# A change to a kernel

A Trainium2 kernel in raw Bass. Each change is traced through the code before it is run; then its result is given, and at the end why.

## The inputs

From the reference program:

~~~python
kernel_name = 'mk_gnn_resnorm_d1_gnn_r8_4d5555'
~~~

The reference program's inputs, by name, type and shape:

~~~text
x: float32 [12500, 128]
src: int32 [200000]
dst: int32 [200000]
edge_type_9: int32 [200000]
L0_gnn_W_msg: float32 [128, 128]
L0_gnn_b_msg: float32 [128]
L0_gnn_edge_embed: float32 [9, 128]
L0_gnn_W_ih: float32 [384, 128]
L0_gnn_W_hh: float32 [384, 128]
L0_gnn_b_ih: float32 [384]
L0_gnn_b_hh: float32 [384]
~~~

## The kernel

This version passes the check below.

~~~python
import math
import concourse.bass as bass
from concourse import mybir
from contextlib import ExitStack
N, H, E, NT = 12500, 128, 200000, 9
P = 128
G = 4
TILES = 1564
T0 = 504
NG = TILES - T0
GROUPS = NG // G
EP = TILES * P
W = 96
D = 15
NB = 3
DB = D // NB
HI = 98
TAIL = N - (HI - 1) * P
BC = DB * HI
RING = 23
KB = 4
ROUNDS = TILES // RING
GP = 384
DP = 512
BN = 256
LOW0 = 4 * BN
CB0 = 6
DCAP = BN * CB0
R = 13 * BN
NBLK = (N + BN - 1) // BN
ACC = N + 100
DUMP = N
EPS = 1e-5
MARGIN = 130.0
PARTS = 4
XU = 4
UNITS = -(-HI // XU)
PRE = 10
PER = 3
Z0 = 3
SETTLED = 8
LEAD = 5
REST = 4
AHEAD = 3
SWITCH = 18
STEPS = (2, 3)
SHIFT = 3
DW = DCAP + D + 1
XS = 3 * HI * H // 2
F32 = mybir.dt.float32
BF16 = mybir.dt.bfloat16
F16 = mybir.dt.float16
I32 = mybir.dt.int32
U16 = mybir.dt.uint16
ALU = mybir.AluOpType
ACT = mybir.ActivationFunctionType
AX = mybir.AxisListType.X
ET = mybir.EngineType
def place(rank):
    return N * (rank / E) ** 2
def width(g):
    r = min(E, T0 * P + 512 * (g + 1))
    nodes = 512 * 2.0 * N * r / (E * E)
    return min(W, 4 * math.ceil((nodes + 7.0 * math.sqrt(512.0) * nodes / 512 + 4) / 4))
def dense_groups():
    out, t = [], 0
    while t < T0:
        best = 1
        for k in (2, 3, 4, 5, 6, 8, 12, 16):
            r = (t + k) * P
            per_node = E * E / (2.0 * N * r)
            if place(r) - place(t * P) + 5.5 * math.sqrt(P * k) / per_node + 1 <= D - 1:
                best = k
        best = min(best, T0 - t)
        out.append((t, best))
        t += best
    while len(out) % 4:
        i = max(range(len(out)), key=lambda j: out[j][1])
        t, k = out[i]
        out[i:i + 1] = [(t, k - k // 2), (t + k - k // 2, k // 2)]
    return out
DG = dense_groups()
QUADS = len(DG) // 4
def runs():
    out = []
    for j, (t, k) in enumerate(DG):
        if out and out[-1][2] == k:
            out[-1][3] += 1
        else:
            out.append([j, t, k, 1])
    return out
STAGES = ("hh", "ms", "ih", "rz", "t2", "th", "yt", "turn", "bn", "sd", "ln")
SLOTS = (("hh", "ms"), ("ih", "rz"), (), ("t2", "th", "zero"), ("yt",), (), ("turn",), ("bn", "sd"), ("ln",))
def dense_units():
    units = []
    for q in range(QUADS + 1):
        for s in range(4):
            if q < QUADS:
                t, k = DG[4 * q + s]
                units += [(0.63, ("B", 4 * q + s, e)) for e in range(t, t + k)]
            if q:
                units.append((1.84, ("F", q - 1, s)))
        if q:
            units.append((0.0, ("A", q - 1)))
    return units
def schedule():
    units = dense_units()
    cost = {"hh": 3.1, "ih": 1.4, "turn": 0.3}
    total = sum(w for w, _ in units) + 4.8 * (NBLK - REST // 3) + 0.5 * (GROUPS - REST - LEAD)
    items, lb, ub, lbd, low, clear, lowd = [], [], [], [], LOW0, LOW0 + Z0 * BN, 0
    first, second, main = list(range(LOW0 // BN)), list(range(LOW0 // BN, CB0)), list(range(CB0, NBLK))
    done, spent, active, late, added = 0, 0.0, [], None, 0
    def pick(g, top):
        if first and (added == QUADS or place(DG[4 * added][0] * P) - MARGIN >= BN * (first[0] + 1)):
            return first.pop(0)
        if late is not None and second:
            return second.pop(0)
        if main and (g >= GROUPS or top - MARGIN >= BN * (main[0] + 1)):
            return main.pop(0)
        return None
    def step(g, top):
        nonlocal done, low, lowd, clear
        out = []
        for a in list(active):
            slot = a.pop(0)
            for it in slot:
                if it[0] == "zero":
                    clear = max(clear, BN * (it[2] + 1) + R)
            out += slot
            if not a:
                active.remove(a)
        if late is None:
            free = not active
        else:
            free = len(active) < 2 and (not active or len(SLOTS) - len(active[-1]) >= SHIFT - 1)
        b = pick(g, top) if free else None
        if b is not None:
            slots = [[(s, done, b) for s in slot if s != "zero" or b >= CB0] for slot in SLOTS]
            if b >= CB0:
                low = BN * (b + 1)
                if b == CB0:
                    slots[0].insert(0, ("merge",))
                elif (BN * b - LOW0) % R == 0:
                    slots[0].insert(0, ("wrap", b))
            elif b < LOW0 // BN:
                lowd = BN * (b + 1)
            done += 1
            active.append(slots)
        return out
    x = PRE
    for g in range(GROUPS):
        ub.append(float(clear - W))
        top = place(min(E, T0 * P + 512 * (g + 1)))
        assert top + MARGIN < clear - W
        chunks = [[("G", g)]]
        for _ in range(PER):
            if x < UNITS + 2:
                chunks.append([("X", x)])
                x += 1
        if Z0 <= g - SETTLED + Z0 < R // BN:
            chunks.append([("clear", g - SETTLED + Z0)])
            clear = LOW0 + BN * (g - SETTLED + Z0 + 1)
        if not units and late is None and low > DCAP:
            late = done
        n = STEPS[late is not None]
        outs = [step(g, place(T0 * P + 512 * g)) for _ in range(n)]
        lb.append(float(low))
        spent += sum(cost.get(it[0], 0.0) for out in outs for it in out) + (0.5 if g >= LEAD else 0.0)
        while units and g >= LEAD and spent <= total * (g - LEAD) / (GROUPS - REST - LEAD):
            w, u = units.pop(0)
            spent += w
            chunks.append([u])
            if u[0] == "A":
                lbd += 4 * [float(lowd)]
                added += 1
        chunks[min(1, len(chunks) - 1)].append(("GA", g))
        for c in range(n):
            chunks[max(min(1, len(chunks) - 1), (len(chunks) * c) // n)].extend(outs[c])
        for c in chunks:
            items += c
    assert not units and late is not None and x == UNITS + 2
    items.append(("end",))
    while active or first or second or main:
        items += step(GROUPS, N)
    return items, lb, ub, late, lbd
ITEMS, LB, UB, LATE, LBD = schedule()
WG = [width(g) for g in range(GROUPS)]
ORDER = [it[2] for it in ITEMS if it[0] == "hh"]
def updates_before():
    n, start, out = 0, 0, {}
    for it in ITEMS:
        if it[0] in ("G", "end"):
            start = n
        if it[0] == "hh":
            out[("sums", it[1])] = start
        out[it] = n
        if it[0] in ("merge", "wrap"):
            start = n + 2
        n += {"GA": 1, "A": 8, "zero": 1, "clear": 1, "merge": 2, "wrap": 2}.get(it[0], 0)
    return out
BEFORE = updates_before()
def wing(i, slow):
    return 0 if slow or i < LATE else (i - LATE + 1) % 2
def before(i, slow):
    j = i - 1
    while j >= 0 and wing(j, slow) != wing(i, slow):
        j -= 1
    return j + 1
def gnn_kernel(nc, x, xT, srcT, dstT, dstG, dstD, dstE, typT, low, wmT, bmsg, emb, wihT, whhT, bih, bhh, out):
    ctx = ExitStack()
    with ctx:
        def sb(name, shape, dt=F32):
            return ctx.enter_context(nc.sbuf_tensor(name, shape, dt))
        def pb(name, shape):
            return ctx.enter_context(nc.psum_tensor(name, shape, F32))
        def sem(name):
            return ctx.enter_context(nc.semaphore(name))
        mem = sb("mem", [P, XS + 2 * (R + W) + 2 * DW])
        xs = mem[:, 0:XS].bitcast(BF16).rearrange("p (h c f) -> p h c f", c=3, h=HI)
        ring = mem[:, XS:XS + 2 * (R + W)].rearrange("p (a n) -> p a n", a=2)
        den = mem[:, XS + 2 * (R + W):XS + 2 * (R + W) + 2 * DW].rearrange("p (a n) -> p a n", a=2)
        whole = mem[:, 0:2 * ACC].rearrange("p (a n) -> p a n", a=2)
        bbufs = sb("bbufs", [P, 2, HI * 4 * D], F16)
        Bb = [bbufs[:, k, :].rearrange("p (h d) -> p h d", h=HI) for k in range(2)]
        bbuf = bbufs[:, :, :].rearrange("p a n -> p (a n)").bitcast(F32)
        x1 = ring[:, 0, R - 4 * XU * H:R].rearrange("p (c n) -> p c n", c=4)
        gI = bbuf[:, 0:1536].bitcast(I32).rearrange("p (j e) -> p j e", j=3)
        dstI = bbuf[:, 1536:1536 + TILES].bitcast(I32)
        typI = bbuf[:, 3100:3100 + TILES].bitcast(I32)
        hiI = bbuf[:, 4664:4664 + T0].bitcast(I32)
        loI = bbuf[:, 4664 + T0:4664 + 2 * T0].bitcast(I32)
        idx = sb("idx", [P, TILES], I32)
        rel = sb("rel", [P, GROUPS, G], F16)
        key = sb("key", [P, T0], F16)
        lo = sb("lo", [P, T0], F16)
        dre = sb("dre", [P, T0], F16)
        typ = sb("typ", [P, TILES], F16)
        gbI = sb("gbI", [1, GROUPS], I32)
        dbI = sb("dbI", [1, len(DG)], I32)
        chk = bbuf[0:1, 0:3 * GROUPS + 3 * len(DG)]
        vi = sb("vi", [1, 8])
        flag = sb("flag", [1, 1], I32)
        dbase = sb("dbase", [P, len(DG)])
        dmax = sb("dmax", [1, len(DG)])
        iota = sb("iota", [P, D * HI], F16)
        iotaF = sb("iotaF", [P, W])
        ident = sb("ident", [P, P])
        nid = sb("nid", [P, P], BF16)
        xg = sb("xg", [P, RING, 3 * H], BF16)
        ohs = sb("ohs", [P, AHEAD, G * W])
        lbF = ohs[0:1, :, :].rearrange("p a w -> p (a w)")[:, 0:3 * GROUPS + len(DG)]
        tohb = sb("tohb", [P, AHEAD, G, NT], BF16)
        ohk = sb("ohk", [P, KB, D * HI], BF16)
        ohl = sb("ohl", [P, KB, P], BF16)
        ohd = sb("ohd", [P, 2, 4, D], BF16)
        tohd = sb("tohd", [P, 2, 4, NT], BF16)
        tohs = sb("tohs", [P, NT])
        spare = sb("spare", [P, 1])
        mm = sb("mm", [P, 2, 3])
        md = sb("md", [P, 2, 4])
        cb = sb("cb", [NT, 2, 4 * D])
        wm = sb("wm", [P, H])
        em = sb("em", [NT, H])
        bmb = sb("bmb", [NT, H])
        wih = sb("wih", [P, 3 * H])
        whh = sb("whh", [P, 3 * H])
        bi = sb("bi", [P, 3])
        bh = sb("bh", [P, 3])
        bs = sb("bs", [P, 2])
        eps = sb("eps", [P, 1])
        xb = sb("xb", [P, 2, BN])
        arena = sb("arena", [P, 8 * BN])
        temps = [arena[:, 0:6 * BN], mem[:, 0:6 * BN]]
        rzs = [a[:, 0:2 * BN].rearrange("p (a n) -> p a n", a=2) for a in temps]
        tns = [a[:, 2 * BN:5 * BN].rearrange("p (a n) -> p a n", a=3) for a in temps]
        yTs = [a[:, 5 * BN:6 * BN] for a in temps]
        yo = arena[:, 6 * BN:8 * BN].rearrange("p (a s h) -> p a s h", a=2, s=2)
        gm = arena[:, 0:2 * GP].rearrange("p (a g) -> p a g", a=2)
        dm = arena[:, 768:768 + 2 * DP].rearrange("p (a g) -> p a g", a=2)
        dI = ohk[:, :, :].rearrange("p k n -> p (k n)")[:, 0:2 * DP].bitcast(I32).rearrange("p (j e) -> p j e", j=4)
        st = sb("st", [P, 2, 6])
        mv = sb("mv", [P, 2, 2])
        rs = sb("rs", [P, 2])
        sd = sb("sd", [P, 2])
        x_d = nc.dram_tensor("x_split", (N, 3 * H), BF16, kind="Internal").ap()
        g_d = nc.dram_tensor("g_scratch", (2 * GP,), F32, kind="Internal").ap()
        d_d = nc.dram_tensor("d_scratch", (2 * DP,), F32, kind="Internal").ap()
        psb = pb("psb", [P, NB, 512])
        psf = pb("psf", [P, 512])
        psg = pb("psg", [P, 512])
        pA = pb("pA", [P, 512])
        pB = pb("pB", [P, 512])
        pC = pb("pC", [P, 512])
        xbank = [pA[:, :], pB[:, :], pC[:, :], psf[:, :]]
        banks = [(pA[:, :], pB[:, :], pC[:, :]), (psb[:, 0, :], psb[:, 1, :], psb[:, 2, :])]
        g2 = psg[:, 0:2 * W].rearrange("p (a w) -> p a w", a=2)
        g2s = psg[:, 0:2 * P].rearrange("p (a w) -> p a w", a=2)
        names = ("s_idx s_gl s_dl s_dt s_tl s_lb s_w s_io s_id s_d s_mg s_md s_sg s_sd2 s_bg s_bd2 s_fl "
                 "s_used s_oh s_grp s_acc s_ok  s_kd s_bd s_eb s_fd s_toh s_tr s_sl s_main "
                 "s_pm s_ms s_hh s_pg s_rz s_t2 s_n s_y s_pt s_mv s_sd s_ln s_xc s_p1 s_xe s_p2 s_xl s_xw s_nid").split()
        S = {n: sem(n) for n in names}
        s_g = [sem(f"s_g{i}") for i in range(RING)]
        s_xd = [sem(f"s_xd{i}") for i in range(4)]
        s_x = [sem(f"s_x{i}") for i in range(2)]
        s_o = [sem(f"s_o{i}") for i in range(2)]
        def xg32(slot):
            return xg[:, slot, 0:2 * H].bitcast(F32)
        def onehots(g):
            w = WG[g]
            f = ohs[:, g % AHEAD, 0:G * w]
            halves = f.bitcast(BF16).rearrange("p (g w k) -> p g w k", g=G, k=2)
            return f.rearrange("p (g w) -> p g w", g=G), halves[:, :, :, 1]
        def unit(u):
            return u * XU, min((u + 1) * XU, HI)
        def size(b):
            n = min(BN, N - b * BN)
            return b * BN, n, n // 2
        def read_flag(engine):
            return nc.values_load(flag[0:1, 0:1], engines=[engine], min_val=0, max_val=4 * GP,
                                  skip_runtime_bounds_check_because="a count of violated conditions")
        def store(sp, i):
            n0, n, q = size(ORDER[i])
            sp.wait_ge(S["s_ln"], i + 1)
            sp.dma_start(out[n0:n0 + n, :].rearrange("(p s) h -> p (s h)", s=2),
                         yo[0:q, i % 2, :, :].rearrange("p s h -> p (s h)")).then_inc(s_o[i % 2], 16)
        block = ctx.enter_context(nc.Block())
        @block.sync
        def _(sp):
            sp.dma_start(gI[:, :, :], dstG).then_inc(S["s_gl"], 16)
            sp.dma_start(dstI, dstT).then_inc(S["s_dt"], 16)
            sp.dma_start(typI, typT).then_inc(S["s_tl"], 16)
            sp.dma_start(lbF, low).then_inc(S["s_lb"], 16)
            def load_x(u):
                if u >= 4:
                    sp.wait_ge(S["s_p1"], u - 3)
                h0, h1 = unit(u)
                full = min(h1, HI - 1)
                sp.dma_start(x1[:, u % 4, 0:(full - h0) * H].rearrange("p (h f) -> p h f", f=H),
                             x[h0 * P:full * P, :].rearrange("(h p) f -> p h f", p=P)).then_inc(s_xd[u % 4], 16)
                if full < h1:
                    sp.dma_start(x1[0:TAIL, u % 4, (full - h0) * H:(h1 - h0) * H],
                                 x[full * P:N, :]).then_inc(s_xd[u % 4], 16)
            for u in range(4):
                load_x(u)
            sp.wait_ge(S["s_mg"], 1)
            sp.dma_start(g_d.rearrange("(a p j) -> p a j", a=2, j=3), mm[:, :, :]).then_inc(S["s_sg"], 16)
            sp.wait_ge(S["s_sg"], 16)
            sp.dma_start(gm.rearrange("p a g -> p (a g)"), g_d.partition_broadcast(P)).then_inc(S["s_bg"], 16)
            sp.wait_ge(S["s_md"], 1)
            sp.dma_start(d_d.rearrange("(a p j) -> p a j", a=2, j=4), md[:, :, :]).then_inc(S["s_sd2"], 16)
            sp.wait_ge(S["s_sd2"], 16)
            sp.dma_start(dm.rearrange("p a g -> p (a g)"), d_d.partition_broadcast(P)).then_inc(S["s_bd2"], 16)
            for u in range(4, PRE):
                load_x(u)
            sp.wait_ge(S["s_fl"], 1)
            bad = read_flag(ET.SP)
            def split_out(u):
                h0, h1 = unit(u)
                full = min(h1, HI - 1)
                sp.wait_ge(S["s_xl"], u + 1)
                sp.dma_start(x_d[h0 * P:full * P, :].rearrange("(h p) f -> p h f", p=P),
                             xs[:, h0:full, :, :].rearrange("p h c f -> p h (c f)")).then_inc(S["s_xw"], 16)
                if full < h1:
                    sp.dma_start(x_d[full * P:N, :],
                                 xs[0:TAIL, full, :, :].rearrange("p c f -> p (c f)")).then_inc(S["s_xw"], 16)
            with sp.If(bad == 0):
                for u in range(UNITS + 5):
                    if PRE <= u < UNITS:
                        load_x(u)
                    if u >= 5:
                        split_out(u - 5)
            for i, b in enumerate(ORDER):
                n0, n, q = size(b)
                if i >= 2:
                    sp.wait_ge(S["s_y"], i - 1)
                sp.dma_start(xb[:, i % 2, 0:n], xT[:, n0:n0 + n]).then_inc(s_x[i % 2], 16)
                if i >= 2:
                    store(sp, i - 2)
            for i in range(NBLK - 2, NBLK):
                store(sp, i)
            for j in range(2):
                sp.wait_ge(s_o[j], 16 * len(ORDER[j::2]))
        @block.gpsimd
        def _(pool):
            pool.iota(iota[:, :], [[1, D * HI]], base=0, channel_multiplier=0,
                      allow_small_or_imprecise_dtypes=True).then_inc(S["s_io"], 1)
            pool.iota(iotaF[:, :], [[1, W]], base=0, channel_multiplier=0,
                      allow_small_or_imprecise_dtypes=True).then_inc(S["s_io"], 1)
            pool.memset(ident[:, :], 0.0).then_inc(S["s_id"], 1)
            pool.wait_ge(S["s_id"], 1)
            pool.affine_select(out=ident[:, :], in_=ident[:, :], compare_op=ALU.not_equal, fill=1.0,
                               base=0, pattern=[[-1, P]], channel_multiplier=1).then_inc(S["s_id"], 1)
            pool.wait_ge(S["s_idx"], 16)
            def gather(p, split):
                if p >= RING:
                    pool.wait_ge(S["s_used"], p - RING + 1)
                pool.indirect_dma_start(
                    out=xg[:, p % RING, :] if split else xg32(p % RING), out_offset=None, in_=x_d if split else x,
                    in_offset=bass.IndirectOffsetOnAxis(ap=idx[:, p:p + 1], axis=0),
                ).then_inc(s_g[p % RING], 16)
            for p in range(SWITCH * G):
                gather(p, False)
            pool.wait_ge(S["s_fl"], 1)
            bad = read_flag(ET.Pool)
            with pool.If(bad == 0):
                pool.wait_ge(S["s_xw"], 16 * (UNITS + 1))
                for p in range(SWITCH * G, NG):
                    gather(p, True)
            with pool.Else():
                for p in range(SWITCH * G, TILES):
                    gather(p, False)
        @block.vector
        def _(v):
            cnt = [0]
            def link(ins):
                cnt[0] += 1
                ins.then_inc(S["s_d"], 1)
                v.wait_ge(S["s_d"], cnt[0])
            def more(ins):
                cnt[0] += 1
                ins.then_inc(S["s_d"], 1)
            def settle():
                v.wait_ge(S["s_d"], cnt[0])
            v.wait_ge(S["s_id"], 2)
            v.tensor_scalar(nid[:, :], ident[:, :], -1.0, None, ALU.mult).then_inc(S["s_nid"], 1)
            v.wait_ge(S["s_gl"], 16)
            v.tensor_reduce(mm[:, 0, :], gI, AX, ALU.min)
            v.tensor_reduce(mm[:, 1, :], gI, AX, ALU.max).then_inc(S["s_mg"], 1)
            v.wait_ge(S["s_dl"], 16)
            v.tensor_reduce(md[:, 0, :], dI, AX, ALU.min)
            v.tensor_reduce(md[:, 1, :], dI, AX, ALU.max).then_inc(S["s_md"], 1)
            more(v.memset(den[:, :, :], 0.0))
            more(v.memset(ring[:, :, 0:Z0 * BN], 0.0))
            more(v.memset(ring[:, :, R:R + W], 0.0))
            more(v.memset(psg[:, 0:2 * P], 0.0))
            more(v.memset(eps[:, :], EPS))
            v.wait_ge(S["s_tl"], 16)
            more(v.tensor_copy(typ[:, :], typI))
            v.wait_ge(S["s_dt"], 16)
            v.wait_ge(S["s_bg"], 16)
            more(v.tensor_tensor(rel[:, :, :], dstI[:, 0:NG].rearrange("p (g t) -> p g t", t=G),
                                 gm[:, 0, 0:GROUPS].unsqueeze(2).to_broadcast([P, GROUPS, G]), ALU.subtract))
            v.wait_ge(S["s_lb"], 16)
            g0 = gm[0:1, 0, 0:GROUPS]
            nd = len(DG)
            def part(t, k, n):
                return t[:, k * GROUPS:k * GROUPS + n]
            more(v.tensor_tensor(part(chk, 0, GROUPS), gm[0:1, 1, 0:GROUPS], g0, ALU.subtract))
            more(v.tensor_tensor(part(chk, 1, GROUPS), part(lbF, 0, GROUPS), g0, ALU.is_gt))
            more(v.tensor_tensor(part(chk, 2, GROUPS), part(lbF, 1, GROUPS), g0, ALU.is_lt))
            v.wait_ge(S["s_bd2"], 16)
            for j, t, k, n in runs():
                more(v.tensor_reduce(dbase[:, j:j + n],
                                     dm[:, 0, t:t + n * k].rearrange("p (n k) -> p n k", k=k), AX, ALU.min))
                more(v.tensor_reduce(dmax[:, j:j + n],
                                     dm[0:1, 1, t:t + n * k].rearrange("p (n k) -> p n k", k=k), AX, ALU.max))
            settle()
            c1, c2, c3 = (chk[:, 3 * GROUPS + k * nd:3 * GROUPS + (k + 1) * nd] for k in range(3))
            more(v.tensor_tensor(part(chk, 0, GROUPS), part(chk, 0, GROUPS), part(lbF, 2, GROUPS), ALU.is_ge))
            more(v.tensor_scalar(c1, dmax[:, :], float(DCAP), None, ALU.is_ge))
            more(v.tensor_tensor(c3, part(lbF, 3, nd), dbase[0:1, :], ALU.is_gt))
            link(v.tensor_tensor(c2, dmax[:, :], dbase[0:1, :], ALU.subtract))
            link(v.tensor_scalar(c2, c2, float(D), None, ALU.is_ge))
            link(v.tensor_reduce(vi[:, 0:1], chk, AX, ALU.add))
            v.tensor_copy(flag[:, :], vi[:, 0:1]).then_inc(S["s_fl"], 1)
            v.wait_ge(S["s_idx"], 16)
            more(v.tensor_scalar(hiI, idx[:, NG:TILES], 7, None, ALU.arith_shift_right))
            more(v.tensor_scalar(loI, idx[:, NG:TILES], P - 1, None, ALU.bitwise_and))
            more(v.tensor_copy(dbI[:, :], dbase[0:1, :]))
            for j, t, k, n in runs():
                more(v.tensor_tensor(dre[:, t:t + n * k].rearrange("p (n k) -> p n k", k=k),
                                     dstI[:, NG + t:NG + t + n * k].rearrange("p (n k) -> p n k", k=k),
                                     dbase[:, j:j + n].unsqueeze(2).to_broadcast([P, n, k]), ALU.subtract))
            over = chk[:, 0:GROUPS]
            for _ in range((N - LOW0) // R):
                link(v.tensor_scalar(over, g0, float(LOW0 + R), float(R), ALU.is_ge, ALU.mult))
                link(v.tensor_tensor(g0, g0, over, ALU.subtract))
            more(v.tensor_scalar(gbI[:, :], g0, float(LOW0), None, ALU.subtract))
            more(v.tensor_copy(lo[:, :], loI))
            more(v.scalar_tensor_tensor(out=key[:, :], in0=dre[:, :], scalar=float(HI), in1=hiI,
                                        op0=ALU.mult, op1=ALU.add))
            v.wait_ge(S["s_w"], 16 * 7)
            more(v.tensor_tensor(em[:, :], em[:, :], bmb[:, :], ALU.add))
            link(v.tensor_tensor(bs[:, :], bi[:, 0:2], bh[:, 0:2], ALU.add))
            v.wait_ge(S["s_io"], 2)
            v.wait_ge(S["s_fl"], 1)
            bad = read_flag(ET.DVE)
            def final(kind, i, b, slow, seen):
                n0, n, q = size(b)
                k = wing(i, slow)
                _, pB, pC = banks[k]
                r = rzs[k][:, :, 0:n]
                yT = yTs[k]
                o = (n0 - LOW0) % R
                t = tns[k][:, :, 0:n]
                xx = xb[:, i % 2, 0:n]
                if kind == "t2":
                    v.wait_ge(S["s_rz"], 2 * i + 2)
                    v.wait_ge(S["s_pg"], i + 1)
                    link(v.scalar_tensor_tensor(out=t[:, 0, :], in0=pB[:, 0:n], scalar=bh[:, 2:3],
                                                in1=r[:, 0, :], op0=ALU.add, op1=ALU.mult))
                    v.tensor_tensor(t[:, 1, :], t[:, 0, :], pB[:, BN:BN + n], ALU.add).then_inc(S["s_t2"], 1)
                elif kind == "yt":
                    v.wait_ge(S["s_n"], i + 1)
                    more(v.tensor_tensor(t[:, 0, :], xx, t[:, 2, :], ALU.subtract))
                    more(v.tensor_tensor(t[:, 1, :], xx, t[:, 2, :], ALU.add))
                    v.wait_ge(S["s_d"], cnt[0] - 1)
                    link(v.tensor_tensor(t[:, 0, :], t[:, 0, :], r[:, 1, :], ALU.mult))
                    v.wait_ge(S["s_pg"], i + 1)
                    v.tensor_tensor(yT[:, 0:n], t[:, 0, :], t[:, 1, :], ALU.add).then_inc(S["s_y"], 1)
                elif kind == "bn":
                    v.wait_ge(S["s_pt"], i + 1)
                    for s in range(2):
                        more(v.bn_stats(st[0:q, s, :], pC[0:q, BN + s * H:BN + (s + 1) * H]))
                    for s in range(2):
                        v.wait_ge(S["s_d"], cnt[0] - 1 + s)
                        ins = v.bn_aggr(mv[0:q, s, :], st[0:q, s, :])
                    ins.then_inc(S["s_mv"], 1)
                elif kind == "ln":
                    v.wait_ge(S["s_sd"], i + 1)
                    if i >= 2:
                        v.wait_ge(s_o[i % 2], 16 * (i // 2))
                    link(v.reciprocal(rs[0:q, :], sd[0:q, :]))
                    for s in range(2):
                        ins = v.tensor_scalar(yo[0:q, i % 2, s, :], pC[0:q, BN + s * H:BN + (s + 1) * H],
                                              mv[0:q, s, 0:1], rs[0:q, s:s + 1], ALU.subtract, ALU.mult)
                    ins.then_inc(S["s_ln"], 1)
                    v.wait_ge(S["s_ln"], i + 1)
                elif kind == "zero":
                    v.wait_ge(S["s_pm"], i + 1)
                    v.wait_ge(S["s_acc"], seen)
                    v.memset(ring[:, :, o:o + n], 0.0).then_inc(S["s_acc"], 1)
            linked = cnt[0]
            with v.If(bad == 0):
                settle()
                regs = {}
                def prepare(it):
                    if it[0] == "G":
                        g = it[1]
                        b, w = g % AHEAD, WG[g]
                        if g >= AHEAD:
                            v.wait_ge(S["s_grp"], g - AHEAD + 1)
                        v.tensor_tensor(onehots(g)[0], rel[:, g, :].unsqueeze(2).to_broadcast([P, G, w]),
                                        iotaF[:, 0:w].unsqueeze(1).to_broadcast([P, G, w]), ALU.is_equal)
                        v.tensor_tensor(tohb[:, b, :, :],
                                        typ[:, g * G:g * G + G].unsqueeze(2).to_broadcast([P, G, NT]),
                                        iotaF[:, 0:NT].unsqueeze(1).to_broadcast([P, G, NT]),
                                        ALU.is_equal).then_inc(S["s_oh"], 1)
                    elif it[0] == "B":
                        _, j, e = it
                        b = e % KB
                        if e >= KB:
                            v.wait_ge(S["s_kd"], e - KB + 1)
                        if e % 4 == 0:
                            m = e // 4 % 2
                            v.tensor_tensor(ohd[:, m, :, :], dre[:, e:e + 4].unsqueeze(2).to_broadcast([P, 4, D]),
                                            iota[:, 0:D].unsqueeze(1).to_broadcast([P, 4, D]), ALU.is_equal)
                            v.tensor_tensor(tohd[:, m, :, :],
                                            typ[:, NG + e:NG + e + 4].unsqueeze(2).to_broadcast([P, 4, NT]),
                                            iota[:, 0:NT].unsqueeze(1).to_broadcast([P, 4, NT]), ALU.is_equal)
                        v.tensor_scalar(ohl[:, b, :], iota[:, 0:P], lo[:, e:e + 1], None, ALU.is_equal)
                        v.tensor_scalar(ohk[:, b, :], iota[:, :], key[:, e:e + 1], None,
                                        ALU.is_equal).then_inc(S["s_ok"], 1)
                def load_bases(table, at, k, hi):
                    _, vals = nc.values_load_multi_w_load_instructions(
                        table[0:1, at:at + k], engines=[ET.DVE], min_val=0, max_val=hi,
                        skip_runtime_bounds_check_because="the least destination of a group is a node")
                    return vals
                def consume(it):
                    seen = BEFORE[it]
                    if it[0] == "GA":
                        g = it[1]
                        if g % 4 == 0:
                            for j, q in enumerate(load_bases(gbI, g, min(4, GROUPS - g), R - 1)):
                                regs[g + j] = q
                        v.wait_ge(S["s_grp"], g + 1)
                        if seen:
                            v.wait_ge(S["s_acc"], seen)
                        d = ring[:, :, bass.ds(regs[g], WG[g])]
                        v.tensor_tensor(d, d, g2[:, :, 0:WG[g]], ALU.add).then_inc(S["s_acc"], 1)
                    elif it[0] == "clear":
                        if it[1] == Z0:
                            v.wait_ge(S["s_p1"], UNITS)
                        o = it[1] * BN
                        v.memset(ring[:, :, o:o + BN], 0.0).then_inc(S["s_acc"], 1)
                    elif it[0] == "merge":
                        v.wait_ge(S["s_acc"], seen)
                        m = den[:, :, LOW0:DCAP]
                        v.tensor_tensor(m, m, ring[:, :, 0:DCAP - LOW0], ALU.add).then_inc(S["s_acc"], 1)
                        v.wait_ge(S["s_acc"], seen + 1)
                        v.memset(ring[:, :, 0:DCAP - LOW0], 0.0).then_inc(S["s_acc"], 1)
                    elif it[0] == "wrap":
                        v.wait_ge(S["s_acc"], seen)
                        m = ring[:, :, 0:W]
                        v.tensor_tensor(m, m, ring[:, :, R:R + W], ALU.add).then_inc(S["s_acc"], 1)
                        v.wait_ge(S["s_acc"], seen + 1)
                        v.memset(ring[:, :, R:R + W], 0.0).then_inc(S["s_acc"], 1)
                    elif it[0] == "A":
                        q = it[1]
                        bases = load_bases(dbI, 4 * q, 4, DCAP - 1)
                        v.wait_ge(S["s_fd"], q + 1)
                        for s in range(4):
                            v.wait_ge(S["s_acc"], seen + max(0, 2 * s - 1))
                            d = den[:, 0, bass.ds(bases[s], D)]
                            v.tensor_tensor(d, d, psf[:, s * D:(s + 1) * D], ALU.add).then_inc(S["s_acc"], 1)
                            if s:
                                v.wait_ge(S["s_acc"], seen + 2 * s)
                            c = den[0:NT, 1, bass.ds(bases[s], D)]
                            v.tensor_tensor(c, c, cb[:, q % 2, s * D:(s + 1) * D], ALU.add).then_inc(S["s_acc"], 1)
                    elif it[0] in STAGES or it[0] == "zero":
                        final(*it, False, seen)
                ahead = {None: [("G", 0)]}
                for kind, back in (("G", AHEAD - 1), ("B", KB - 1)):
                    own = [it for it in ITEMS if it[0] == kind]
                    for a, it in enumerate(own):
                        if it != ("G", 0):
                            ahead.setdefault((own[a - back] if kind == "B" else ("GA", own[a - back][1])) if a >= back
                                             else ("G", 0), []).append(it)
                for it in ahead[None]:
                    prepare(it)
                for it in ITEMS:
                    consume(it)
                    for nxt in ahead.get(it, []):
                        prepare(nxt)
            with v.Else():
                cnt[0] = linked
                settle()
                v.wait_ge(S["s_p1"], PRE)
                v.wait_ge(S["s_xe"], PRE - 1)
                v.wait_ge(S["s_xl"], PRE - 2)
                link(v.memset(mem[:, 0:2 * ACC], 0.0))
                v.drain().then_inc(S["s_sl"], 1)
                with v.Fori(0, ROUNDS) as i:
                    for s in range(RING):
                        t = i * RING + s
                        v.wait_ge(S["s_tr"], t + 1)
                        v.tensor_tensor(tohs[:, :], typ[:, bass.ds(t, 1)].to_broadcast([P, NT]),
                                        iotaF[:, 0:NT], ALU.is_equal).then_inc(S["s_toh"], 1)
                        v.wait_ge(S["s_tr"], t + 2)
                        v.memset(spare[:, :], 0.0)
                        with v.Fori(0, P) as e:
                            d = nc.values_load(dstE[0:1, bass.ds(t * P + e, 1)], engines=[ET.DVE],
                                               min_val=0, max_val=DUMP,
                                               skip_runtime_bounds_check_because="a destination is a node")
                            q = whole[:, :, bass.ds(d, 1)]
                            v.tensor_tensor(q, q, g2s[:, :, bass.ds(e, 1)], ALU.add)
                            v.drain()
                        v.drain().then_inc(S["s_sl"], 1)
                v.drain().then_inc(S["s_main"], 1)
                for i, b in enumerate(ORDER):
                    for s in STAGES:
                        final(s, i, b, True, 0)
        @block.tensor
        def _(pe):
            def split(t):
                if t < UNITS:
                    h0, h1 = unit(t)
                    m = (h1 - h0) * H
                    pe.wait_ge(s_xd[t % 4], 16 * (t // 4 + 1) + (16 if h1 == HI else 0))
                    if t >= 4:
                        pe.wait_ge(S["s_xl"], t - 3)
                    pe.matmul(xbank[t % 4][:, 0:m], ident[:, :], x1[:, t % 4, 0:m], start=True, stop=True,
                              skip_group_check=True)
                    pe.wait_ge(S["s_xc"], t + 1)
                    pe.matmul(xbank[t % 4][:, 0:m], nid[:, :], xs[:, h0:h1, 0, :], start=False,
                              stop=True, skip_group_check=True).then_inc(S["s_p1"], 1)
                if 1 <= t <= UNITS:
                    h0, h1 = unit(t - 1)
                    m = (h1 - h0) * H
                    pe.wait_ge(S["s_xe"], t)
                    pe.matmul(xbank[(t - 1) % 4][:, 0:m], nid[:, :], xs[:, h0:h1, 1, :], start=False,
                              stop=True, skip_group_check=True).then_inc(S["s_p2"], 1)
            pe.wait_ge(S["s_id"], 2)
            pe.wait_ge(S["s_nid"], 1)
            for t in range(PRE):
                split(t)
            pe.wait_ge(S["s_fl"], 1)
            bad = read_flag(ET.PE)
            def final(kind, i, b, slow, seen):
                n0, n, q = size(b)
                xx = xb[:, i % 2, 0:n]
                w = wing(i, slow)
                p = before(i, slow)
                pA, pB, pC = banks[w]
                yT = yTs[w]
                if kind == "hh":
                    if slow:
                        pe.wait_ge(S["s_main"], 1)
                    else:
                        pe.wait_ge(S["s_acc"], seen)
                    o = (n0 - LOW0) % R
                    sums = whole[:, :, n0:n0 + n] if slow else \
                        den[:, :, n0:n0 + n] if b < CB0 else ring[:, :, o:o + n]
                    if p:
                        pe.wait_ge(S["s_ln"], p)
                    if i == 0 and not slow:
                        pe.wait_ge(S["s_xl"], UNITS)
                    if w and p == 0:
                        pe.wait_ge(S["s_eb"], 3 * len(DG))
                    pe.matmul(pC[:, 0:n], wm[:, :], sums[:, 0, :], start=True, stop=False,
                              skip_group_check=True)
                    pe.matmul(pC[:, 0:n], em[:, :], sums[0:NT, 1, :], start=False, stop=True,
                              skip_group_check=True).then_inc(S["s_pm"], 1)
                    pe.wait_ge(s_x[i % 2], 16 * (i // 2 + 1))
                    if p:
                        pe.wait_ge(S["s_rz"], 2 * p)
                        pe.wait_ge(S["s_t2"], p)
                    for k, (bank, o) in enumerate(((pA, 0), (pA, BN), (pB, 0))):
                        pe.matmul(bank[:, o:o + n], whh[:, k * H:(k + 1) * H], xx, start=(o == 0),
                                  stop=(k == 2), skip_group_check=True)
                elif kind == "ih":
                    pe.wait_ge(S["s_ms"], i + 1)
                    for k, (bank, o) in enumerate(((pA, 0), (pA, BN), (pB, BN))):
                        ins = pe.matmul(bank[:, o:o + n], wih[:, k * H:(k + 1) * H], yT[:, 0:n], start=False,
                                        stop=True, skip_group_check=True)
                    ins.then_inc(S["s_pg"], 1)
                elif kind == "turn":
                    pe.wait_ge(S["s_y"], i + 1)
                    yv = yT[:, 0:n].rearrange("f (p s) -> f s p", s=2)
                    for s in range(2):
                        ins = pe.transpose(pC[0:q, BN + s * H:BN + (s + 1) * H], yv[:, s, :], ident[:, :])
                    ins.then_inc(S["s_pt"], 1)
            with pe.If(bad == 0):
                pe.wait_ge(S["s_id"], 2)
                for it in ITEMS:
                    if it[0] == "G":
                        g = it[1]
                        w = WG[g]
                        oh, oh16 = onehots(g)
                        pe.wait_ge(S["s_oh"], g + 1)
                        if g:
                            pe.wait_ge(S["s_acc"], BEFORE[("GA", g - 1)] + 1)
                        for j in range(G):
                            p = g * G + j
                            pe.wait_ge(s_g[p % RING], 16 * (p // RING + 1))
                            if g < SWITCH:
                                ins = pe.matmul(g2[:, 0, 0:w], xg32(p % RING), oh[:, j, :], start=(j == 0),
                                                stop=(j == G - 1), skip_group_check=True)
                            else:
                                for c in range(3):
                                    ins = pe.matmul(g2[:, 0, 0:w], xg[:, p % RING, c * H:(c + 1) * H], oh16[:, j, :],
                                                    start=(j == 0 and c == 0), stop=(j == G - 1 and c == 2),
                                                    skip_group_check=True)
                            ins.then_inc(S["s_used"], 1)
                        for j in range(G):
                            ins = pe.matmul(g2[0:NT, 1, 0:w], tohb[:, g % AHEAD, j, :], oh16[:, j, :], start=False,
                                            stop=(j == G - 1), skip_group_check=True)
                        ins.then_inc(S["s_grp"], 1)
                    elif it[0] == "X":
                        split(it[1])
                    elif it[0] == "B":
                        _, j, e = it
                        t_j, k_j = DG[j]
                        first, last = e == t_j, e == t_j + k_j - 1
                        pe.wait_ge(S["s_ok"], e + 1)
                        b = e % KB
                        for i in range(NB):
                            if j and first:
                                pe.wait_ge(S["s_eb"], 3 * (j - 1) + i + 1)
                            pe.matmul(psb[:, i, 0:BC], ohl[:, b, :], ohk[:, b, i * BC:(i + 1) * BC],
                                      start=first, stop=last, skip_group_check=True)
                        pe.matmul(psb[0:NT, 0, BC:BC + D], tohd[:, e // 4 % 2, e % 4, :], ohd[:, e // 4 % 2, e % 4, :],
                                  start=False,
                                  stop=last, skip_group_check=True).then_inc(S["s_kd"], 1)
                    elif it[0] == "F":
                        _, q, f = it
                        if f == 0:
                            pe.wait_ge(S["s_eb"], 3 * (4 * q + 4))
                            if q == 0:
                                pe.wait_ge(S["s_xl"], UNITS)
                            else:
                                pe.wait_ge(S["s_acc"], BEFORE[("A", q - 1)] + 8)
                        for h in range(HI * f // PARTS, HI * (f + 1) // PARTS):
                            kk = P if h < HI - 1 else TAIL
                            for c in range(3):
                                ins = pe.matmul(psf[:, 0:4 * D], xs[0:kk, h, c, :], Bb[q % 2][0:kk, h, :],
                                                start=(h == 0 and c == 0), stop=(h == HI - 1 and c == 2),
                                                skip_group_check=True)
                        if f == PARTS - 1:
                            ins.then_inc(S["s_fd"], 1)
                    elif it[0] in STAGES:
                        final(*it, False, BEFORE[("sums", it[1])] if it[0] == "hh" else 0)
            with pe.Else():
                pe.wait_ge(S["s_id"], 2)
                pe.drain().then_inc(S["s_tr"], 1)
                with pe.Fori(0, ROUNDS) as i:
                    for s in range(RING):
                        t = i * RING + s
                        pe.wait_ge(s_g[s], (i + 1) * 16)
                        pe.wait_ge(S["s_toh"], t + 1)
                        pe.wait_ge(S["s_sl"], t + 1)
                        pe.transpose(g2s[:, 0, :], xg32(s), ident[:, :]).then_inc(S["s_used"], 1)
                        pe.transpose(g2s[0:NT, 1, :], tohs[:, :], ident[:, :]).then_inc(S["s_tr"], 1)
                for i, b in enumerate(ORDER):
                    for s in STAGES:
                        final(s, i, b, True, 0)
        @block.scalar
        def _(act):
            act.dma_start(idx[:, :], srcT).then_inc(S["s_idx"], 16)
            act.dma_start(dI, dstD).then_inc(S["s_dl"], 16)
            act.dma_start(wm[:, :], wmT).then_inc(S["s_w"], 16)
            act.dma_start(em[:, :], emb).then_inc(S["s_w"], 16)
            act.dma_start(bmb[:, :], bmsg.partition_broadcast(NT)).then_inc(S["s_w"], 16)
            act.dma_start(wih[:, :], wihT).then_inc(S["s_w"], 16)
            act.dma_start(whh[:, :], whhT).then_inc(S["s_w"], 16)
            act.dma_start(bi[:, :], bih).then_inc(S["s_w"], 16)
            act.dma_start(bh[:, :], bhh).then_inc(S["s_w"], 16)
            def split(t):
                if t < UNITS:
                    h0, h1 = unit(t)
                    act.wait_ge(s_xd[t % 4], 16 * (t // 4 + 1) + (16 if h1 == HI else 0))
                    act.copy(xs[:, h0:h1, 0, :], x1[:, t % 4, 0:(h1 - h0) * H].rearrange("p (h f) -> p h f", f=H)
                             ).then_inc(S["s_xc"], 1)
                for back, c, done, ready in ((1, 1, "s_xe", "s_p1"), (2, 2, "s_xl", "s_p2")):
                    if back <= t < UNITS + back:
                        h0, h1 = unit(t - back)
                        act.wait_ge(S[ready], t - back + 1)
                        act.copy(xs[:, h0:h1, c, :], xbank[(t - back) % 4][:, 0:(h1 - h0) * H]
                                 .rearrange("p (h f) -> p h f", f=H)).then_inc(S[done], 1)
            for t in range(PRE):
                split(t)
            act.wait_ge(S["s_fl"], 1)
            bad = read_flag(ET.Activation)
            def final(kind, i, b, slow):
                n0, n, q = size(b)
                w = wing(i, slow)
                p = before(i, slow)
                pA, _, pC = banks[w]
                rz, tn, msg = rzs[w], tns[w], yTs[w]
                if kind == "ms":
                    act.wait_ge(S["s_pm"], i + 1)
                    if p:
                        act.wait_ge(S["s_pt"], p)
                    if w and p == 0:
                        act.wait_ge(S["s_fd"], QUADS)
                    act.copy(msg[:, 0:n], pC[:, 0:n]).then_inc(S["s_ms"], 1)
                elif kind == "rz":
                    act.wait_ge(S["s_pg"], i + 1)
                    if p:
                        act.wait_ge(S["s_y"], p)
                    for k in range(2):
                        act.activation(rz[:, k, 0:n], pA[:, k * BN:k * BN + n], ACT.Sigmoid,
                                       bias=bs[:, k:k + 1]).then_inc(S["s_rz"], 1)
                elif kind == "th":
                    act.wait_ge(S["s_t2"], i + 1)
                    act.activation(tn[:, 2, 0:n], tn[:, 1, 0:n], ACT.Tanh, bias=bi[:, 2:3]).then_inc(S["s_n"], 1)
                elif kind == "sd":
                    act.wait_ge(S["s_mv"], i + 1)
                    if i:
                        act.wait_ge(S["s_ln"], i)
                    act.activation(sd[0:q, :], mv[0:q, :, 1], ACT.Sqrt, bias=eps[0:q, 0:1]).then_inc(S["s_sd"], 1)
            with act.If(bad == 0):
                for it in ITEMS:
                    if it[0] == "X":
                        split(it[1])
                    elif it[0] == "B":
                        _, j, e = it
                        if e == sum(DG[j]) - 1:
                            q, s = j // 4, j % 4
                            act.wait_ge(S["s_kd"], e + 1)
                            if s == 0 and q >= 2:
                                act.wait_ge(S["s_fd"], q - 1)
                                act.wait_ge(S["s_acc"], BEFORE[("A", q - 2)] + 8)
                            for i in range(NB):
                                o = s * D + i * DB
                                ins = act.copy(Bb[q % 2][:, :, o:o + DB].rearrange("p h d -> p d h"),
                                               psb[:, i, 0:BC].rearrange("p (d h) -> p d h", d=DB))
                                if i == 0:
                                    ins = act.copy(cb[:, q % 2, s * D:(s + 1) * D], psb[0:NT, 0, BC:BC + D])
                                ins.then_inc(S["s_eb"], 1)
                    elif it[0] in STAGES:
                        final(*it, False)
            with act.Else():
                for i, b in enumerate(ORDER):
                    for s in STAGES:
                        final(s, i, b, True)
def kernel(x, src, dst, edge_type_9, L0_gnn_W_msg, L0_gnn_b_msg, L0_gnn_edge_embed, L0_gnn_W_ih,
           L0_gnn_W_hh, L0_gnn_b_ih, L0_gnn_b_hh):
    import numpy as np
    import concourse.bacc as bacc
    from concourse.bass_utils import run_bass_kernel_spmd
    cut = T0 * P
    def lay(a):
        return np.ascontiguousarray(a)
    def turned(a, fill):
        a = np.asarray(a)
        return np.concatenate([a[cut:], np.full(EP - E, fill, a.dtype), a[:cut]])
    def by_tile(a, fill):
        return lay(turned(a, fill).reshape(TILES, P).T)
    def repeated(a, n):
        return np.concatenate([a, np.repeat(a[-1:], n - a.shape[0])])
    x, dst = np.asarray(x), np.asarray(dst)
    arrays = {
        "x": lay(x),
        "xT": lay(x.T),
        "srcT": by_tile(src, 0),
        "dstT": by_tile(dst, -1),
        "dstG": repeated(dst[cut:], GP * G * P).reshape(P, 3, G * P),
        "dstD": repeated(dst[:cut], DP * P).reshape(P, 4, P),
        "dstE": turned(dst, DUMP).reshape(1, EP),
        "typT": by_tile(edge_type_9, 0),
        "low": np.array([LB + UB + [float(w) for w in WG] + LBD], np.float32),
        "wmT": lay(np.asarray(L0_gnn_W_msg).T),
        "bmsg": lay(np.asarray(L0_gnn_b_msg)),
        "emb": lay(np.asarray(L0_gnn_edge_embed)),
        "wihT": lay(np.asarray(L0_gnn_W_ih).T),
        "whhT": lay(np.asarray(L0_gnn_W_hh).T),
        "bih": lay(np.asarray(L0_gnn_b_ih).reshape(3, H).T),
        "bhh": lay(np.asarray(L0_gnn_b_hh).reshape(3, H).T),
    }
    nc = bacc.Bacc("TRN2", target_bir_lowering=False, num_devices=1)
    args = [nc.dram_tensor(f"in_{k}", a.shape, mybir.dt.from_np(a.dtype), kind="ExternalInput").ap()
            for k, a in arrays.items()]
    out = nc.dram_tensor("out_0", (N, H), F32, kind="ExternalOutput").ap()
    gnn_kernel(nc, *args, out)
    r = run_bass_kernel_spmd(nc, [{f"in_{k}": a for k, a in arrays.items()}], core_ids=[0])
    return r.results[0]["out_0"]
~~~

## The check

Each version is built for the chip and then run in the instruction-level simulator with its race detector on. The run must end, and the outputs must be finite and agree with the reference within bounds. A version can fail by a data race, a semaphore race, a deadlock, NaN or inf, wrong values, a read of memory that it has not written, or a refusal by the build. The simulator fills memory that was never written with NaN and refuses most reads of bytes that still belong to an earlier tile.

## Change 1, to the kernel above

~~~diff
--- before.py
+++ after.py
@@ -456,7 +456,7 @@
                                      dm[0:1, 1, t:t + n * k].rearrange("p (n k) -> p n k", k=k), AX, ALU.max))
             settle()
             c1, c2, c3 = (chk[:, 3 * GROUPS + k * nd:3 * GROUPS + (k + 1) * nd] for k in range(3))
-            more(v.tensor_tensor(part(chk, 0, GROUPS), part(chk, 0, GROUPS), part(lbF, 2, GROUPS), ALU.is_ge))
+            more(v.tensor_tensor(part(chk, 0, GROUPS), part(chk, 0, GROUPS), part(lbF, 2, GROUPS), ALU.is_lt))
             more(v.tensor_scalar(c1, dmax[:, :], float(DCAP), None, ALU.is_ge))
             more(v.tensor_tensor(c3, part(lbF, 3, nd), dbase[0:1, :], ALU.is_gt))
             link(v.tensor_tensor(c2, dmax[:, :], dbase[0:1, :], ALU.subtract))
~~~

### Trace

1. One hunk, in the vector block's precheck. The comparison written to `part(chk, 0, GROUPS)` changes from `ALU.is_ge` to `ALU.is_lt`. It touches 265 floats of `chk`, read against `part(lbF, 2, GROUPS)` (the widths WG). No semaphore, shape or index changes.

2. What does the row hold? It first receives `gm[0:1, 1, 0:GROUPS]` minus `g0`, the destination span of each group, and `settle()` closes that write. Previously span >= width gave 1, a violation. Now span < width gives 1. GROUPS = (1564-504)/4 = 265. On data that passes, every span is below its width, so each of the 265 groups now contributes 1.

3. `link(v.tensor_reduce(vi[:, 0:1], chk, AX, ALU.add))` sums to 265, provided the other checks stay zero. `flag` becomes 265, below `max_val=4 * GP` = 1536. The operand forms are unchanged, so nothing here is newly illegal.

4. All engines read the same flag after `s_fl`, so SP skips its If and Pool, DVE, PE and ACT take Else. The question is whether the fallback, unused until now, is sound.

5. Gather counts. Pool issues p = 0..71, waiting from p = 23 on `s_used`. PE reaches its Else after `s_fl`, which DVE produces without `s_used`. Round 0 slot 0: PE sends `s_tr` 1, DVE builds `tohs` and sends `s_toh` 1, DVE's earlier drain gave `s_sl` 1, and `s_g[0]` reaches 16. Two transposes then raise `s_used` to 1 and `s_tr` to 2. DVE accumulates 128 edges and sends `s_sl` 2. A middle trip, t = 782, is round 34, slot 0: PE needs `s_g[0]` 560 and `s_toh`, `s_sl` 783. The last, t = 1563, needs `s_tr` 1565, and PE supplies 1 + 1564. No cycle appears.

6. Values. Gathers stay unsplit from `x`, PE transposes fp32 into `g2s`, and DVE adds one column into `whole[:, :, d]`, draining before the next. Padding goes to DUMP = 12500, inside ACC = 12600. `final` waits on `s_main` and reads `whole`, always with wing 0. The arithmetic is that of the layer, so wrong values are not suggested. About 200,192 inner trips make a long run; whether a time limit cuts it off is not in the printed lines.

7. Entry to the DVE Else: `link(v.memset(mem[:, 0:2 * ACC], 0.0))` covers floats 0..25199. XS = 3*98*128/2 = 18816, so all of `xs` is covered, and `x1` at 20096..22143 too. Which early readers must be finished? The waits are `s_p1 >= 10`, `s_xe >= 9`, `s_xl >= 8`.

8. `x1` readers: the ident matmul of unit 9 precedes its `s_p1` increment, and ACT's `s_xc` copy feeds the nid matmul that makes that increment. `s_p1` 10 closes these, and the DMAs before them. The `xs[..., 0, :]` readers are the nid matmuls, also closed by `s_p1`.

9. `xs[..., 1, :]` readers are the second nid matmuls, which increment `s_p2`. At t = 9 PE runs unit 9's first pair, giving `s_p1` 10, then `pe.wait_ge(S["s_xe"], t)` with t = 9, then reads `xs[:, 32:36, 1, :]` for unit 8 and sends `s_p2` 9. Does any DVE wait imply `s_p2` 9? `s_xl` 8 is ACT's copy of unit 7, which waited only for `s_p2 >= 8`. `s_xe` 9 is what releases unit 8's matmul, so it precedes the read. `s_p1` 10 is earlier in PE's queue.

10. Could another chain order it? `s_fl` comes from DVE itself. PE waits for it after the prelude but sends nothing back before the memset; its `s_tr` is first waited for after the memset. `s_bd2`, `s_w`, `s_idx`, `s_io` come from DMAs and Pool, none after unit 8's second matmul. So the read of floats 6144..6911 (chunk 1 within) and the memset are unordered. The Trainium skill's overview says the engines run independently and synchronise only through semaphores, so this read, which stands behind the matmul that raises `s_p1` to 10 in PE's queue, is not covered by DVE's wait for that increment.

11. Weighing: the flipped test sends valid data down the fallback, whose dataflow and counts agree. Its entry lacks an order between PE's last `s_p2` matmul reading `xs` and DVE's clearing of `mem`, whatever the timing. A data race is forecast, met before the edge loop. The remaining doubt is whether the detector reports a pair far apart in time; otherwise the slow path finishes correctly or runs too long.

Verdict before the run: it fails with a data race (chance of passing: 25 in 100).

### Result

The version failed with a data race.

~~~text
RaceCondition: Single-core race (core 0)
WRITE(mem) without proper synchronization with prior op READ(mem) which is PE instruction #29, but this WRITE is only synchronized with PE instructions through #28.
Prior Instruction I-23019 :  PE Matmult wait:S[s_xe]>=9 out=[dt.float32@pA_set:[[512, 128], [1, 512]]] in=[dt.bfloat16@mem_set+12416:[[57536, 128], [384, 4], [1, 128]], dt.bfloat16@nid_set:[[128, 128], [1, 128]]] start_tensor_calc=False stop_tensor_calc=True tile_size=(128, 128) tile_position=(0, 0)  update:S[s_p2]++1
Current Instruction I-20672 : DVE Memset wait:S[s_xl]>=8 out=[dt.float32@mem_set:[[28768, 128], [1, 25200]]] mode=Const constant=0  update:S[s_d]++1
~~~

## Trying a fix

Step 9 found this: PE instruction #29 is unit 8's chunk-1 matmul (offset 12416 = 32*384 + 128), raising `s_p2` to 9. DVE's memset is ordered only through #28, which raises `s_p1` to 10; it needs a wait for `s_p2` at `PRE - 1`.

~~~diff
--- before.py
+++ after.py
@@ -627,4 +627,5 @@
                 settle()
                 v.wait_ge(S["s_p1"], PRE)
+                v.wait_ge(S["s_p2"], PRE - 1)
                 v.wait_ge(S["s_xe"], PRE - 1)
                 v.wait_ge(S["s_xl"], PRE - 2)
~~~

PE raises `s_p2` exactly nine times in its prelude, for t = 1 to 9, so the wait is reachable and covers instruction #29, the last read of `xs` on this path. The fallback adds no later `s_p2` increment, so no count can overtake. What remains is the fallback behind the memset, which has never run: its 200192 edge trips may meet a limit, or a hidden race may show. Its counts agree, so a pass is somewhat likelier. Chance of passing: 66 in 100.

The patched version passed the check.

The run confirms that this wait closes the reported pair and that the fallback ends with values within bounds; it was not run on a chip. The patch cures the fault and keeps `ALU.is_lt`, so the guard itself stays inverted: valid data takes the fallback, and data whose every span reached its width, with the other checks at zero, would take the fast path, whose one-hots cover only `WG[g]` columns. It gives up only the overlap of unit 8's last matmul with the clear. A DVE wait for `s_tr` at 1 before the memset would also serve, since PE's drain comes after the matmul and raises it without waiting for anything that DVE does after `s_fl`.

## Why change 1 failed

The rule that decides the case comes from the skill's overview: the engines run independently and synchronise only through semaphores; the message shows that this write is synchronized with PE instructions only through #28. In the passing kernel `bad == 0` kept the fallback's memset from running, so the missing wait did no harm there.

On a chip the code suggests no wrong output (not run): unit 8's result goes to pA, no fallback copy reads it, and the first `hh` restarts that bank with `start=(o == 0)`.

The trace in hindsight. The forecast was right. Steps 9 and 10 decided it: step 9 holds, and so does step 10's conclusion that the read and the memset are unordered. Step 10's "sends nothing back before the memset" is not right as worded, since PE's first `s_tr` increment does not wait for the memset and may come before it, but DVE does not wait for it there. Recounted: 265 groups, floats 6144..6911, `x1` at 20096..22143, `s_g[0]` 560 at t = 782, and 1565 for the last `s_tr` all hold.

Step 11's doubt, whether the pair would be reported, is settled by the message. Step 6's doubt about run length, and the question in step 4 whether the fallback is sound, are settled for this check by the patched version, which keeps `ALU.is_lt` and passed. Steps 2 and 3 assumed the test data met every guard. The passing kernel bears that out: with a non-zero flag its own fallback would have met the same race. The trace did not follow the dead pA result, so it left the chip's side open.

To carry over. When a flipped guard sends a kernel into a fallback that reuses a buffer, list each other engine's last accesses to that buffer and find a wait for that access's own increment, or for one ordered after its completion; a wait on the semaphore that released a read does not cover that read.
